# A change to a kernel

A Trainium2 kernel in Tile for eight cores. Each change is traced through the code before it is run; then its result is given, and at the end why.

## The inputs

From the reference program:

~~~python
kernel_name = 'mk_cond_seq_d1_seqx_r4_0dc797'
~~~

The reference program's inputs, by name, type and shape, before any split over the cores:

~~~text
x: bfloat16 [32, 64, 288]
cond_1152: bfloat16 [32, 288]
L0_cond_w_adaln: bfloat16 [288, 1728]
L0_cond_b_adaln: bfloat16 [1728]
L0_cond_w_qkv: bfloat16 [288, 864]
L0_cond_b_qkv: bfloat16 [864]
L0_cond_w_proj: bfloat16 [288, 288]
L0_cond_b_proj: bfloat16 [288]
L0_cond_w_gate: bfloat16 [288, 4]
L0_cond_w1: bfloat16 [4, 288, 1152]
L0_cond_b1: bfloat16 [4, 1152]
L0_cond_w2: bfloat16 [4, 1152, 288]
L0_cond_b2: bfloat16 [4, 288]
~~~

## The kernel

This version passes the check below.

~~~python
import concourse.bass as bass
import concourse.tile as tile
from concourse import mybir
from concourse.kernels.custom_comms.operand import get_peer_info
from concourse.libnrt import ArmIdentity
from concourse.masks import make_identity
F32 = mybir.dt.float32
BF16 = mybir.dt.bfloat16
ALU = mybir.AluOpType
ACTF = mybir.ActivationFunctionType
AX = mybir.AxisListType
ENG = mybir.EngineType
C = 288
KC = 96
NH = 16
HD = 18
NE = 4
H = 1152
NCH = H // 128
EPS = 1e-6
def input_shard_spec():
    return {
        "x": (("core_a", "core_b", "hbm"), None, None),
        "cond_1152": (("core_a", "core_b", "hbm"), None),
    }
def free_ap(ap, dims):
    return bass.AP(ap.tensor, ap.offset, [list(ap.ap[0])] + [list(d) for d in dims])
def rows(k):
    return KC + 1 if k == 2 else KC
def kernel(tc: tile.TileContext, ins: dict, outs: list) -> None:
    nc = tc.nc
    x_d, cond_d = ins["x"], ins["cond_1152"]
    wa_d, ba_d = ins["L0_cond_w_adaln"], ins["L0_cond_b_adaln"]
    wq_d, bq_d = ins["L0_cond_w_qkv"], ins["L0_cond_b_qkv"]
    wp_d, bp_d = ins["L0_cond_w_proj"], ins["L0_cond_b_proj"]
    wg_d = ins["L0_cond_w_gate"]
    w1_d, b1_d = ins["L0_cond_w1"], ins["L0_cond_b1"]
    w2_d, b2_d = ins["L0_cond_w2"], ins["L0_cond_b2"]
    out = outs[0]
    groups = [list(range(8))]
    TT = range(2)
    def split(ap):
        return ap.rearrange("(k p) n -> p k n", p=KC)
    with (
        tc.sbuf_pool(name="const", bufs=1) as cp,
        tc.sbuf_pool(name="work", bufs=2) as wk,
        tc.sbuf_pool(name="hid", bufs=2) as hp,
        tc.psum_pool(name="psA", bufs=3) as psA,
        tc.psum_pool(name="psS", bufs=1) as psS,
        tc.psum_pool(name="psW", bufs=1) as psW,
    ):
        cond = cp.tile([4, C], BF16, name="cond")
        nc.scalar.dma_start(out=cond[:], in_=cond_d[:, :])
        x_sb = cp.tile([128, 2, C], BF16, name="x_sb")
        nc.sync.dma_start(
            out=x_sb[:],
            in_=x_d.rearrange("b n c -> (b n) c").rearrange("(t p) c -> p t c", p=128),
        )
        wa = cp.tile([KC + 1, 3, 6 * C], BF16, name="wa")
        wq = cp.tile([KC + 1, 3, 3 * C], BF16, name="wq")
        wp = cp.tile([KC + 1, 3, C], BF16, name="wp")
        wg = cp.tile([128, 3, NE], BF16, name="wg")
        b2 = cp.tile([128, C], BF16, name="b2")
        b1r = cp.tile([NE * NCH, 128], BF16, name="b1r")
        w1 = [cp.tile([128, 2, H], BF16, name=f"w1_{e}") for e in range(NE)]
        w1r = cp.tile([128, NE, 2, 128], BF16, name="w1r")
        w1s = cp.tile([128, 128], BF16, name="w1s")
        w2 = [cp.tile([128, NCH, C], BF16, name=f"w2_{e}") for e in range(NE)]
        nc.sync.dma_start(out=wa[0:KC, :, 0 : 2 * C], in_=split(wa_d[:, 0 : 2 * C]))
        nc.scalar.dma_start(out=wq[0:KC], in_=split(wq_d[:, :]))
        nc.sync.dma_start(out=wa[KC : KC + 1, 2, :], in_=ba_d[:].unsqueeze(0))
        nc.sync.dma_start(out=wq[KC : KC + 1, 2, :], in_=bq_d[:].unsqueeze(0))
        nc.sync.dma_start(out=wa[0:KC, :, 2 * C : 6 * C], in_=split(wa_d[:, 2 * C : 6 * C]))
        nc.sync.dma_start(out=wp[0:KC], in_=split(wp_d[:, :]))
        nc.sync.dma_start(out=wp[KC : KC + 1, 2, :], in_=bp_d[:].unsqueeze(0))
        warm = cp.tile([128, 128], BF16, name="warm")
        nc.vector.memset(warm[:], 0.0)
        ident = cp.tile([128, 128], BF16, name="ident")
        make_identity(nc, ident[:])
        nhalf = cp.tile([128, 1], F32, name="nhalf")
        nc.gpsimd.memset(nhalf[:], -0.5)
        hT = cp.tile([KC + 1, 3, 256], BF16, name="hT")
        oT = cp.tile([KC + 1, 3, 256], BF16, name="oT")
        nT = cp.tile([128, 3, 256], BF16, name="nT")
        sT = cp.tile([KC + 1, 3, 4], BF16, name="sT")
        for z in (sT, hT, oT):
            nc.vector.memset(z[KC : KC + 1, 2, :], 1.0)
        vaug = cp.tile([128, 4, NH, HD + 1], BF16, name="vaug")
        nc.gpsimd.memset(vaug[:, :, :, HD : HD + 1], 1.0)
        nc.vector.memset(wg[:], 0.0)
        nc.vector.memset(b2[:], 0.0)
        cwp = [cp.tile([128, 128], BF16, name=f"cwp{t}") for t in TT]
        l8 = [cp.tile([128, 8], F32, name=f"l8_{t}") for t in TT]
        for t in TT:
            nc.vector.memset(cwp[t][:], 0.0)
            nc.vector.memset(l8[t][:], -3e38)
        for e in range(NE):
            nc.sync.dma_start(out=w1[e][:], in_=w1_d[e, 0:256, :].rearrange("(k p) n -> p k n", p=128))
            if e == 0:
                for i in range(4):
                    for jj in range(2):
                        c0 = jj * 512 + i * 128
                        nc.sync.dma_start(
                            out=w1r[32 * i : 32 * i + 32, :, jj, :],
                            in_=w1_d[:, 256:288, c0 : c0 + 128].rearrange("e r c -> r e c"),
                        )
                for f in range(NE):
                    nc.sync.dma_start(out=w1s[32 * f : 32 * f + 32, :], in_=w1_d[f, 256:288, 1024:1152])
                nc.sync.dma_start(out=wg[:, 0:2, :], in_=wg_d[0:256, :].rearrange("(k p) n -> p k n", p=128))
                nc.sync.dma_start(out=wg[0:32, 2, :], in_=wg_d[256:288, :])
                nc.sync.dma_start(out=b1r[:], in_=b1_d.rearrange("e (j c) -> (e j) c", c=128))
                nc.sync.dma_start(out=b2[0:NE, :], in_=b2_d[:, :])
            nc.sync.dma_start(out=w2[e][:], in_=w2_d[e].rearrange("(k p) n -> p k n", p=128))
        every = [cp.tile([128, 8, C], BF16, name=f"every{t}") for t in TT]
        res = [cp.tile([128, C], BF16, name=f"res{t}") for t in TT]
        def bank(shape, dtype, name, tag="big"):
            return {"b": psA, "w": psW}.get(tag[0], psS).tile(shape, dtype, name=name, tag=tag)
        def keep_warm(n):
            wps = bank([128, 128], F32, "wps", "w")
            for _ in range(n):
                nc.tensor.matmul(wps[:], lhsT=warm[:], rhs=warm[:], start=True, stop=True)
        def mod_cols(name, P, wcol):
            ps = psA.tile([P, 2, 3, 4], F32, name=name, tag="big")
            for q in range(2):
                for cc in range(3):
                    for k in range(3):
                        nc.tensor.matmul(
                            ps[:, q, cc, :],
                            lhsT=wcol(q, cc, k),
                            rhs=sT[0 : rows(k), k, :],
                            start=(k == 0),
                            stop=(k == 2),
                        )
            sh = cp.tile([P, 3, 4], F32, name=name + "_sh")
            sc = cp.tile([P, 3, 4], F32, name=name + "_sc")
            nc.vector.tensor_scalar(sc[:], ps[:, 1], 1.0, None, op0=ALU.add)
            nc.vector.tensor_copy(sh[:], ps[:, 0])
            return sh, sc
        def layernorm_stats(src, tag, between=None):
            st = wk.tile([128, 6], F32, name="st_" + tag, tag="st_" + tag)
            nc.vector.bn_stats(st[:], src)
            mv = wk.tile([128, 2], F32, name="mv_" + tag, tag="mv_" + tag)
            nc.vector.bn_aggr(mv[:], st[:])
            if between is not None:
                between()
            ve = wk.tile([128, 1], F32, name="ve_" + tag, tag="ve_" + tag)
            nc.vector.tensor_scalar(ve[:], mv[:, 1:2], EPS, None, op0=ALU.add)
            rs = wk.tile([128, 1], F32, name="rs_" + tag, tag="rs_" + tag)
            nc.gpsimd.tensor_tensor(rs[:], ve[:], nhalf[:], op=ALU.pow)
            return mv, rs
        def layernorm_apply(src, stats, tag, wide):
            mv, rs = stats
            xh = wk.tile([128, 384 if wide else C], BF16, name="xh_" + tag, tag="xh_" + tag)
            nc.vector.tensor_scalar(xh[:, 0:C], src, mv[:, 0:1], rs[:], op0=ALU.subtract, op1=ALU.mult)
            if wide:
                nc.vector.tensor_copy(
                    xh[:, C:384].rearrange("p (r c) -> p r c", r=3),
                    xh[:, 256:C].unsqueeze(1).broadcast_to([128, 3, 32]),
                )
            return xh
        def transposed(src, kc=KC, tag="big"):
            ps = bank([kc, 3, 128], BF16, "tp", tag)
            for k in range(3):
                nc.tensor.transpose(ps[:, k, :], src[:, k * kc : (k + 1) * kc], ident[:])
            return ps
        def transposed2(src, kc, tags):
            pa = bank([kc, 2, 128], BF16, "tpa", tags[0])
            pb = bank([kc, 1, 128], BF16, "tpb", tags[1])
            for k in (2, 0, 1):
                o = pb[:, 0] if k == 2 else pa[:, k]
                nc.tensor.transpose(o, src[:, k * kc : (k + 1) * kc], ident[:])
            return pa, pb
        def modulate(ps, t, dst, sh, sc):
            kc = sh.shape[0]
            pa, pb = ps
            for k in (2, 0, 1):
                for b in range(2):
                    o = dst[0:kc, k, t * 128 + b * 64 : t * 128 + b * 64 + 64]
                    i = (pb[:, 0] if k == 2 else pa[:, k])[:, b * 64 : b * 64 + 64]
                    c, h = sc[:, k, 2 * t + b : 2 * t + b + 1], sh[:, k, 2 * t + b : 2 * t + b + 1]
                    if k == 2:
                        nc.scalar.activation(o, i, ACTF.Identity, scale=c, bias=h)
                    else:
                        nc.vector.tensor_scalar(o, i, c, h, op0=ALU.mult, op1=ALU.add)
        x1 = [cp.tile([128, C], F32, name=f"x1_{t}") for t in TT]
        gm = [cp.tile([128, 2, C], F32, name=f"gm{t}") for t in TT]
        cols = [slice(t * 128, (t + 1) * 128) for t in TT]
        wqp = cp.tile([KC + 1, 3, 2 * NH * 32], BF16, name="wqp")
        def repack(k, copy):
            copy(
                wqp[0 : rows(k), k].rearrange("p (h d) -> p h d", d=32),
                free_ap(wq[0 : rows(k), k, 0:1], [[HD, 2 * NH], [1, 32]]),
            )
        srep = cp.tile([KC + 1, 3, 4, 64], BF16, name="srep")
        wam = cp.tile([KC + 1, 3, 2, 4, 32], BF16, name="wam")
        b1c = cp.tile([128, NE * NCH], F32, name="b1c")
        qk = {}
        gps_ = []
        vps, sps_, P, pps, PT, ops_, oS, n2, pj_, tg_ = {}, {}, {}, {}, {}, {}, {}, {}, {}, {}
        def project_qk(t, part, copy):
            ps = psA.tile([128, 4, 128], F32, name="qk", tag="big")
            for g in range(4):
                c0 = part * 512 + g * 128
                for k in range(3):
                    nc.tensor.matmul(
                        ps[:, g, :],
                        lhsT=wqp[0 : rows(k), k, c0 : c0 + 128],
                        rhs=hT[0 : rows(k), k, cols[t]],
                        start=(k == 0),
                        stop=(k == 2),
                    )
            dst = wk.tile([128, 4, 128], BF16, name=f"qk{part}", tag=f"qk{part}")
            if copy is None:
                nc.scalar.copy(dst[:, 0:2], ps[:, 0:2])
                nc.vector.tensor_copy(dst[:, 2:4], ps[:, 2:4])
            else:
                copy(dst[:], ps[:])
            qk[t, part] = dst
        for i in range(4):
            P[i] = cp.tile([128, 2, 4, 64], BF16, name=f"P{i}")
        negm = wk.tile([128, 4, 8], BF16, name="negm")
        def scores(t):
            if t == 0:
                for i in range(4):
                    sps_[i] = psS.tile([128, 2, 4, 64], F32, name=f"s{i}", tag=f"s{i}")
            for g in range(4):
                for i in range(4):
                    for bb in range(2):
                        nc.tensor.matmul(
                            sps_[i][64 * bb : 64 * bb + 64, t, g, :],
                            lhsT=qk[t, 0][32 * i : 32 * i + HD, g, 64 * bb : 64 * bb + 64],
                            rhs=qk[t, 1][32 * i : 32 * i + HD, g, 64 * bb : 64 * bb + 64],
                            start=(t == 0 and g == 0),
                            stop=False,
                            skip_group_check=True,
                            tile_position=(32 * i, 64 * bb),
                        )
        def row_max(i):
            nc.vector.tensor_reduce(
                negm[:, i, :], sps_[i][:].rearrange("p t g k -> p (t g) k"), axis=AX.X, op=ALU.max, negate=True
            )
        def softmax(i):
            nc.tensor.matmul(
                sps_[i][:].rearrange("p t g k -> p (t g) k"),
                lhsT=ident[:],
                rhs=negm[:, i, :].unsqueeze(2).broadcast_to([128, 8, 64]),
                start=False,
                stop=True,
                skip_group_check=True,
            )
            nc.scalar.activation(P[i][:], sps_[i][:], ACTF.Exp, scale=float(HD) ** -0.5)
        def values(b):
            ps = psA.tile([128, NH, HD], F32, name="vps", tag="big")
            for k in range(3):
                for dup in range(2):
                    nc.tensor.matmul(
                        ps[64 * dup : 64 * dup + 64].rearrange("p h d -> p (h d)"),
                        lhsT=hT[0 : rows(k), k, b * 64 : b * 64 + 64],
                        rhs=wq[0 : rows(k), k, 2 * C : 3 * C],
                        start=(k == 0),
                        stop=(k == 2),
                        tile_position=(0, 64 * dup),
                    )
            nc.scalar.copy(vaug[:, b, :, 0:HD], ps[:])
        def wcol2(q, cc, k):
            if cc < 2:
                c0 = (3 + q) * C + cc * 128
                return wa[0 : rows(k), k, c0 : c0 + 128]
            return wam[0 : rows(k), k, q].rearrange("p r c -> p (r c)")
        def gate_mod(t, q, copy):
            j = (2, 5)[q]
            ps = psA.tile([128, C], F32, name="gps", tag="big")
            for k in range(3):
                nc.tensor.matmul(
                    ps[:],
                    lhsT=srep[0 : rows(k), k, 2 * t : 2 * t + 2].rearrange("p b n -> p (b n)"),
                    rhs=wa[0 : rows(k), k, j * C : (j + 1) * C],
                    start=(k == 0),
                    stop=(k == 2),
                )
            if copy is None:
                gps_.append(ps)
            else:
                copy(gm[t][:, q], ps[:])
        def preload_gelu():
            d = wk.tile([1, 1], F32, name="d")
            nc.scalar.activation(d[:], warm[0:1, 0:1], ACTF.Gelu_apprx_tanh)
        for t in TT:
            PT[t] = wk.tile([128, 8, 128], BF16, name="PT", tag="PT")
        def flip(t, half):
            ps = bank([128, 4, 128], BF16, "pps", "big" if half == 0 else f"s{t}")
            pps[t, half] = ps
            for u in range(4):
                i, gp = 2 * half + u // 2, u % 2
                nc.tensor.transpose(
                    ps[:, u, :], P[i][:, t, 2 * gp : 2 * gp + 2, :].rearrange("p g k -> p (g k)"), ident[:]
                )
        def flip_copy(t, half, copy):
            copy(PT[t][:, 4 * half : 4 * half + 4], pps[t, half][:])
        def mix(t, half):
            if half == 0:
                ops_[t] = [
                    bank([128, 8, HD + 1], F32, f"ops{h2}", f"s{2 + h2}" if t == 0 else "big") for h2 in range(2)
                ]
            ops = ops_[t]
            for j in range(4 * half, 4 * half + 4):
                i, gp = j // 2, j % 2
                for h2 in range(2):
                    for bb in range(2):
                        nc.tensor.matmul(
                            ops[h2][64 * bb : 64 * bb + 64, j, :],
                            lhsT=PT[t][64 * h2 : 64 * h2 + 64, j, 64 * bb : 64 * bb + 64],
                            rhs=vaug[64 * h2 : 64 * h2 + 64, 2 * t + bb, 8 * gp + 4 * h2 + i, :],
                            start=True,
                            stop=True,
                            skip_group_check=True,
                            tile_position=(64 * h2, 64 * bb),
                        )
        def normalise(t):
            o_sb = wk.tile([128, NH, HD], BF16, name="o_sb", tag="o_sb")
            oS[t] = o_sb
            o_v = o_sb[:].rearrange("p (gp h2 i) d -> p h2 i gp d", gp=2, h2=2, i=4)
            ops = ops_[t]
            r = wk.tile([128, 2, 8, 1], F32, name="r", tag="r")
            for h2 in range(2):
                nc.vector.reciprocal(r[:, h2], ops[h2][:, :, HD : HD + 1])
            for h2 in range(2):
                nc.vector.tensor_tensor(
                    o_v[:, h2],
                    ops[h2][:, :, 0:HD].rearrange("p (i gp) d -> p i gp d", gp=2),
                    r[:, h2].rearrange("p (i gp) d -> p i gp d", gp=2).broadcast_to([128, 4, 2, HD]),
                    op=ALU.mult,
                )
        def turn(t):
            ps = transposed(oS[t][:].rearrange("p h d -> p (h d)"), KC, ("big", "s0")[t])
            nc.scalar.copy(oT[0:KC, :, cols[t]], ps[:])
        def project(t):
            pj = bank([128, C], F32, "pj", f"s{1 + t}")
            for k in range(3):
                nc.tensor.matmul(
                    pj[:],
                    lhsT=oT[0 : rows(k), k, cols[t]],
                    rhs=wp[0 : rows(k), k, :],
                    start=(k == 0),
                    stop=(k == 2),
                )
            pj_[t] = pj
        def residual(t):
            t2 = wk.tile([128, C], F32, name="t2", tag="t1")
            nc.vector.tensor_tensor(t2[:], pj_[t][:], gm[t][:, 0], op=ALU.mult)
            nc.vector.tensor_tensor(x1[t][:], t2[:], x_sb[:, t, :], op=ALU.add)
        cwT = [wk.tile([128, 128], BF16, name=f"cwT{t}", tag=f"cwT{t}") for t in TT]
        cwb = cp.tile([128, NE, 256], BF16, name="cwb")
        def logits(t):
            lg = bank([128, NE], F32, "lg", "w")
            for k in range(3):
                nc.tensor.matmul(lg[:], lhsT=nT[:, k, cols[t]], rhs=wg[:, k, :], start=(k == 0), stop=(k == 2))
            nc.vector.tensor_copy(l8[t][:, 0:NE], lg[:])
        def gates(t):
            l = l8[t]
            m8 = wk.tile([128, 8], F32, name="m8", tag="m8")
            nc.vector.max(m8[:], l[:])
            nm = wk.tile([128, 1], F32, name="nm", tag="nm")
            nc.vector.tensor_scalar(nm[:], m8[:, 0:1], m8[:, 1:2], -0.5, op0=ALU.add, op1=ALU.mult)
            tg = wk.tile([128, NE], F32, name="tg", tag="tg")
            nc.scalar.activation(tg[:], l[:, 0:NE], ACTF.Tanh, bias=nm[:])
            tg_[t] = m8, tg
        def weights(t):
            l = l8[t]
            m8, tg = tg_[t]
            nc.vector.tensor_scalar(tg[:], tg[:], 0.5, 0.5, op0=ALU.mult, op1=ALU.add)
            nc.vector.scalar_tensor_tensor(
                cwp[t][:, 0:NE], l[:, 0:NE], m8[:, 1:2], tg[:], op0=ALU.is_ge, op1=ALU.mult
            )
        def gate_rows(t, step):
            if step == 0:
                cps = bank([128, 128], BF16, "cps", "w")
                nc.tensor.transpose(cps[:], cwp[t][:], ident[:])
                nc.vector.tensor_copy(cwT[t][:], cps[:])
                return
            bps = psA.tile([128, NE, 128], F32, name="bps", tag="big")
            for e in range(NE):
                nc.tensor.matmul(
                    bps[:, e, :], lhsT=ident[:, e : e + 1].broadcast_to([128, 128]), rhs=cwT[t][:],
                    start=True, stop=True, skip_group_check=True,
                )
            nc.vector.tensor_copy(cwb[:, :, cols[t]], bps[:])
        def bias_cols():
            ps = psA.tile([128, NE * NCH], BF16, name="b1ps", tag="big")
            nc.tensor.transpose(ps[:], b1r[:], ident[0 : NE * NCH, 0 : NE * NCH])
            nc.vector.tensor_copy(b1c[:], ps[:])
        with tc.manual_schedule(engines={ENG.PE, ENG.DVE, ENG.Activation, ENG.Pool}):
            V, A = nc.vector.tensor_copy, nc.scalar.copy
            keep_warm(32)
            th = wk.tile([4, C], F32, name="th")
            nc.scalar.activation(th[:], cond[:], ACTF.Tanh, scale=0.5)
            sl = wk.tile([4, C], BF16, name="sl")
            st1 = [layernorm_stats(x_sb[:, 0, :], "a0")]
            nc.vector.scalar_tensor_tensor(sl[:], th[:], 1.0, cond[:], op0=ALU.add, op1=ALU.mult)
            slps = psA.tile([KC, 3, 4], BF16, name="slps", tag="big")
            for k in range(3):
                nc.tensor.transpose(slps[:, k, :], sl[:, k * KC : (k + 1) * KC], ident[0:4, 0:4])
            def halve():
                nc.vector.tensor_scalar(sT[0:KC], slps[:], 0.5, None, op0=ALU.mult)
            st1.append(layernorm_stats(x_sb[:, 1, :], "a1", halve))
            keep_warm(8)
            repack(0, A)
            xh1 = [layernorm_apply(x_sb[:, t, :], st1[t], f"a{t}", False) for t in TT]
            repack(2, nc.gpsimd.tensor_copy)
            repack(1, V)
            nc.gpsimd.tensor_copy(srep[0:KC], sT[0:KC].unsqueeze(3).broadcast_to([KC, 3, 4, 64]))
            nc.gpsimd.memset(srep[KC : KC + 1, 2], 1.0)
            for k in range(3):
                nc.gpsimd.tensor_copy(
                    wam[0 : rows(k), k],
                    free_ap(wa[0 : rows(k), k, 3 * C + 256 : 3 * C + 257], [[C, 2], [0, 4], [1, 32]]),
                )
            sh1, sc1 = mod_cols(
                "m1", KC, lambda q, cc, k: wa[0 : rows(k), k, q * C + cc * KC : q * C + (cc + 1) * KC]
            )
            tp = [transposed2(xh1[t], KC, (f"s{2 * t}", f"s{2 * t + 1}")) for t in TT]
            for t in TT:
                modulate(tp[t], t, hT, sh1, sc1)
            keep_warm(18)
            project_qk(0, 0, A)
            project_qk(0, 1, V)
            project_qk(1, 0, A)
            keep_warm(2)
            scores(0)
            project_qk(1, 1, A)
            values(0)
            keep_warm(4)
            scores(1)
            values(1)
            for i in range(4):
                row_max(i)
            softmax(0)
            values(2)
            softmax(1)
            keep_warm(6)
            softmax(2)
            for t in TT:
                flip(t, 0)
            flip_copy(0, 0, V)
            flip_copy(1, 0, V)
            softmax(3)
            values(3)
            gate_mod(0, 0, None)
            for t in TT:
                flip(t, 1)
            flip_copy(0, 1, V)
            flip_copy(1, 1, A)
            A(gm[0][:, 0], gps_.pop()[:])
            mix(0, 0)
            mix(0, 1)
            sh2, sc2 = mod_cols("m2", 128, wcol2)
            mix(1, 0)
            mix(1, 1)
            normalise(0)
            normalise(1)
            gate_mod(1, 0, None)
            keep_warm(8)
            turn(0)
            A(gm[1][:, 0], gps_.pop()[:])
            keep_warm(8)
            turn(1)
            preload_gelu()
            project(0)
            residual(0)
            st2 = {0: layernorm_stats(x1[0][:], "b0")}
            bias_cols()
            keep_warm(4)
            project(1)
            residual(1)
            n2[0] = layernorm_apply(x1[0][:], st2[0], "b0", True)
            st2[1] = layernorm_stats(x1[1][:], "b1")
            gate_mod(0, 1, A)
            gate_mod(1, 1, A)
            keep_warm(20)
            tp2 = transposed2(n2[0], 128, ("s3", "s0"))
            modulate(tp2, 0, nT, sh2, sc2)
            n2[1] = layernorm_apply(x1[1][:], st2[1], "b1", True)
            keep_warm(18)
        with tc.collective(replica_groups=groups, shared_outs=[every[0][:], every[1][:]], sems=2) as cc:
            def octet(e):
                return [(e, j, j % 4, j // 4) for j in range(8)]
            plan = [
                (octet(0), 0, 128),
                (octet(0), 128, 256),
                (octet(1), 0, 256),
                (octet(2), 0, 256),
                (octet(3), 0, 256),
                ([(e, 8, e, 0) for e in range(NE)], 0, 256),
            ]
            def hidden(group, hooks={}):
                units, c0, c1 = group
                n = c1 - c0
                slots = max(u[3] for u in units) + 1
                banks = [psS.tile([128, slots, n], F32, name=f"hps{i}", tag=f"s{i}") for i in range(4)]
                for e, j, i, s_ in units:
                    lhsT = w1s[32 * i : 32 * i + 32, :] if j == 8 else w1r[32 * i : 32 * i + 32, e, s_, :]
                    nc.tensor.matmul(
                        banks[i][:, s_, :], lhsT=lhsT, rhs=nT[32 * i : 32 * i + 32, 2, c0:c1],
                        start=(s_ == 0), stop=False, skip_group_check=True, tile_position=(32 * i, 0),
                    )
                hs = [hp.tile([128, slots, n], BF16, name=f"hs{i}", tag=f"hs{i}") for i in range(4)]
                if -1 in hooks:
                    hooks[-1]()
                for b_ in range(4):
                    mine = [u for u in units if u[2] == b_]
                    for e, j, i, s_ in mine:
                        for k in range(2):
                            nc.tensor.matmul(
                                banks[i][:, s_, :], lhsT=w1[e][:, k, j * 128 : (j + 1) * 128], rhs=nT[:, k, c0:c1],
                                start=False, stop=(k == 1), skip_group_check=True,
                            )
                    for e, j, i, s_ in mine:
                        g = e * NCH + j
                        nc.scalar.activation(
                            hs[i][:, s_, :], banks[i][:, s_, :], ACTF.Gelu_apprx_tanh, bias=b1c[:, g : g + 1]
                        )
                    if b_ in hooks:
                        hooks[b_]()
                return hs
            def weigh(group, hs):
                units, c0, c1 = group
                n = c1 - c0
                slots = max(u[3] for u in units) + 1
                hw = [hp.tile([128, slots, n], BF16, name=f"hw{i}", tag=f"hw{i}") for i in range(4)]
                for e, j, i, s_ in units:
                    if s_ == slots - 1:
                        nc.vector.tensor_tensor(
                            hw[i][:], hs[i][:], cwb[:, e : e + 1, c0:c1].broadcast_to([128, slots, n]), op=ALU.mult
                        )
                return {(e, j): hw[i][:, s_, :] for e, j, i, s_ in units}
            acc = []
            left = [NE * NCH, NE * NCH]
            def expert_out(t, group, got):
                units, c0, c1 = group
                if not (c0 <= 128 * t < c1):
                    return
                o0 = 128 * t - c0
                for e, j, i, s_ in sorted(units, key=lambda u: (u[2], u[3])):
                    left[t] -= 1
                    nc.tensor.matmul(
                        acc[t][:], lhsT=got[e, j][:, o0 : o0 + 128], rhs=w2[e][:, j, :],
                        start=False, stop=(left[t] == 0),
                    )
            def finish(t):
                tmp = wk.tile([128, C], F32, name="tmp", tag="tmp")
                nc.vector.tensor_tensor(tmp[:], acc[t][:], gm[t][:, 1], op=ALU.mult)
                nc.vector.tensor_tensor(res[t][:], tmp[:], x1[t][:], op=ALU.add)
            arms = {int(a.logical): a for a in (ArmIdentity(k, n=128) for k in range(128))}
            out_v = out.rearrange("b n c -> (b n) c").rearrange("(r t p) c -> p r t c", r=8, t=2)
            def send(t):
                for arm in tc.SwitchCoreId([ENG.Pool, ENG.SP], n=128):
                    rank = arm.logical % 8
                    root = arms[arm.logical - rank]
                    if rank != 0:
                        peer = get_peer_info(arm.pa, root.pa)
                        cc.remote_dma(
                            every[t][:, rank, :],
                            res[t][:],
                            remote_sem=cc.sems[t],
                            pid=peer.peer_pid,
                            routing_id=peer.peer_routing_id,
                            dma_engine_mask=peer.peer_dma_mask,
                        )
                    else:
                        total = 0
                        for r in range(1, 8):
                            src = arms[arm.logical + r]
                            total += bin(get_peer_info(src.pa, arm.pa).peer_dma_mask).count("1")
                        if t == 0:
                            cc.wait_entry_barrier(synchronizes=[every[0][:], every[1][:]])
                        nc.sync.dma_start(out=out_v[:, 0, t, :], in_=res[t][:])
                        cc.wait_inc(cc.sems[t], total, acquire=[every[t][:]])
                        nc.sync.dma_start(out=out_v[:, 1:8, t, :], in_=every[t][:, 1:8, :])
            def open_acc(t):
                a_ = psA.tile([128, C], F32, name=f"acc{t}", tag="big")
                nc.tensor.matmul(a_[:], lhsT=cwT[t][:], rhs=b2[:], start=True, stop=False)
                acc.append(a_)
            V = nc.vector.tensor_copy
            with tc.manual_schedule(engines={ENG.PE, ENG.DVE, ENG.Activation}):
                tp2 = [None]
                def flip_second():
                    tp2[0] = transposed2(n2[1], 128, ("big", "big"))
                logits(0)
                def second():
                    flip_second()
                    weights(0)
                    modulate(tp2[0], 1, nT, sh2, sc2)
                hs = [hidden(plan[0], {-1: lambda: gates(0), 0: second})]
                gate_rows(0, 0)
                keep_warm(10)
                gate_rows(0, 1)
                logits(1)
                hs.append(hidden(plan[1], {-1: lambda: gates(1)}))
                got = [weigh(plan[0], hs[0])]
                weights(1)
                open_acc(0)
                expert_out(0, plan[0], got[0])
                gate_rows(1, 0)
                gate_rows(1, 1)
                open_acc(1)
                got.append(weigh(plan[1], hs[1]))
                for n in range(2, 6):
                    h = hidden(plan[n])
                    got.append(weigh(plan[n], h))
                    for t in TT:
                        if n < 5:
                            expert_out(t, plan[n - 1], got[n - 1])
                for t in TT:
                    for n in (4, 5):
                        expert_out(t, plan[n], got[n])
                    finish(t)
                    send(t)
~~~

## The check

Each version is built for the chip and then run in the instruction-level simulator with its race detector on. The run must end, and the outputs must be finite and agree with the reference within bounds. A version can fail by a data race, a semaphore race, a deadlock, NaN or inf, wrong values, a read of memory that it has not written, or a refusal by the build. The simulator fills memory that was never written with NaN and refuses most reads of bytes that still belong to an earlier tile. Tile gives a tile its slot at its first write; tiles of one tag take their slots in the order in which the code first writes them, while other ready work may be reordered; a deadlock over slots is found when the kernel is built.

## Change 1, to the kernel above

~~~diff
--- before.py
+++ after.py
@@ -44,7 +44,7 @@
     with (
         tc.sbuf_pool(name="const", bufs=1) as cp,
         tc.sbuf_pool(name="work", bufs=2) as wk,
-        tc.sbuf_pool(name="hid", bufs=2) as hp,
+        tc.sbuf_pool(name="hid", bufs=3) as hp,
         tc.psum_pool(name="psA", bufs=3) as psA,
         tc.psum_pool(name="psS", bufs=1) as psS,
         tc.psum_pool(name="psW", bufs=1) as psW,
@@ -61,14 +61,17 @@
         wp = cp.tile([KC + 1, 3, C], BF16, name="wp")
         wg = cp.tile([128, 3, NE], BF16, name="wg")
         b2 = cp.tile([128, C], BF16, name="b2")
+        b1q = cp.tile([128, 2, 2, 128], BF16, name="b1q")
+        ones = cp.tile([128, 128], BF16, name="ones")
+        nc.vector.memset(ones[:], 1.0)
         b1r = cp.tile([NE * NCH, 128], BF16, name="b1r")
         w1 = [cp.tile([128, 2, H], BF16, name=f"w1_{e}") for e in range(NE)]
         w1r = cp.tile([128, NE, 2, 128], BF16, name="w1r")
         w1s = cp.tile([128, 128], BF16, name="w1s")
         w2 = [cp.tile([128, NCH, C], BF16, name=f"w2_{e}") for e in range(NE)]
+        nc.scalar.dma_start(out=wa[KC : KC + 1, 2, :], in_=ba_d[:].unsqueeze(0))
         nc.sync.dma_start(out=wa[0:KC, :, 0 : 2 * C], in_=split(wa_d[:, 0 : 2 * C]))
-        nc.scalar.dma_start(out=wq[0:KC], in_=split(wq_d[:, :]))
-        nc.sync.dma_start(out=wa[KC : KC + 1, 2, :], in_=ba_d[:].unsqueeze(0))
+        nc.sync.dma_start(out=wq[0:KC], in_=split(wq_d[:, :]))
         nc.sync.dma_start(out=wq[KC : KC + 1, 2, :], in_=bq_d[:].unsqueeze(0))
         nc.sync.dma_start(out=wa[0:KC, :, 2 * C : 6 * C], in_=split(wa_d[:, 2 * C : 6 * C]))
         nc.sync.dma_start(out=wp[0:KC], in_=split(wp_d[:, :]))
@@ -104,6 +107,11 @@
                             out=w1r[32 * i : 32 * i + 32, :, jj, :],
                             in_=w1_d[:, 256:288, c0 : c0 + 128].rearrange("e r c -> r e c"),
                         )
+                for i in range(4):
+                    nc.sync.dma_start(
+                        out=b1q[32 * i : 32 * i + 1],
+                        in_=b1_d[0:2, 0:1024].rearrange("e (jj i c) -> i e jj c", jj=2, i=4)[i : i + 1],
+                    )
                 for f in range(NE):
                     nc.sync.dma_start(out=w1s[32 * f : 32 * f + 32, :], in_=w1_d[f, 256:288, 1024:1152])
                 nc.sync.dma_start(out=wg[:, 0:2, :], in_=wg_d[0:256, :].rearrange("(k p) n -> p k n", p=128))
@@ -137,8 +145,12 @@
             nc.vector.tensor_copy(sh[:], ps[:, 0])
             return sh, sc
         def layernorm_stats(src, tag, between=None):
+            return layernorm_end(layernorm_begin(src, tag), tag, between)
+        def layernorm_begin(src, tag):
             st = wk.tile([128, 6], F32, name="st_" + tag, tag="st_" + tag)
             nc.vector.bn_stats(st[:], src)
+            return st
+        def layernorm_end(st, tag, between=None):
             mv = wk.tile([128, 2], F32, name="mv_" + tag, tag="mv_" + tag)
             nc.vector.bn_aggr(mv[:], st[:])
             if between is not None:
@@ -288,7 +300,7 @@
         for t in TT:
             PT[t] = wk.tile([128, 8, 128], BF16, name="PT", tag="PT")
         def flip(t, half):
-            ps = bank([128, 4, 128], BF16, "pps", "big" if half == 0 else f"s{t}")
+            ps = bank([128, 4, 128], BF16, "pps", f"s{2 * half + t}")
             pps[t, half] = ps
             for u in range(4):
                 i, gp = 2 * half + u // 2, u % 2
@@ -300,7 +312,7 @@
         def mix(t, half):
             if half == 0:
                 ops_[t] = [
-                    bank([128, 8, HD + 1], F32, f"ops{h2}", f"s{2 + h2}" if t == 0 else "big") for h2 in range(2)
+                    bank([128, 8, HD + 1], F32, f"ops{h2}", ("big", "s1", "s3")[t * (1 + h2)]) for h2 in range(2)
                 ]
             ops = ops_[t]
             for j in range(4 * half, 4 * half + 4):
@@ -332,10 +344,10 @@
                     op=ALU.mult,
                 )
         def turn(t):
-            ps = transposed(oS[t][:].rearrange("p h d -> p (h d)"), KC, ("big", "s0")[t])
+            ps = transposed(oS[t][:].rearrange("p h d -> p (h d)"), KC, ("s0", "s1")[t])
             nc.scalar.copy(oT[0:KC, :, cols[t]], ps[:])
         def project(t):
-            pj = bank([128, C], F32, "pj", f"s{1 + t}")
+            pj = bank([128, C], F32, "pj", ("s2", "big")[t])
             for k in range(3):
                 nc.tensor.matmul(
                     pj[:],
@@ -425,69 +437,63 @@
             project_qk(0, 0, A)
             project_qk(0, 1, V)
             project_qk(1, 0, A)
-            keep_warm(2)
             scores(0)
             project_qk(1, 1, A)
             values(0)
-            keep_warm(4)
             scores(1)
-            values(1)
             for i in range(4):
                 row_max(i)
+            values(1)
+            sh2, sc2 = mod_cols("m2", 128, wcol2)
             softmax(0)
             values(2)
             softmax(1)
-            keep_warm(6)
+            gate_mod(0, 0, None)
             softmax(2)
+            softmax(3)
             for t in TT:
                 flip(t, 0)
             flip_copy(0, 0, V)
-            flip_copy(1, 0, V)
-            softmax(3)
+            flip(0, 1)
+            flip_copy(0, 1, V)
             values(3)
-            gate_mod(0, 0, None)
-            for t in TT:
-                flip(t, 1)
-            flip_copy(0, 1, V)
+            A(gm[0][:, 0], gps_.pop()[:])
+            flip(1, 1)
+            flip_copy(1, 0, A)
             flip_copy(1, 1, A)
-            A(gm[0][:, 0], gps_.pop()[:])
             mix(0, 0)
             mix(0, 1)
-            sh2, sc2 = mod_cols("m2", 128, wcol2)
+            normalise(0)
+            gate_mod(1, 0, None)
+            turn(0)
             mix(1, 0)
             mix(1, 1)
-            normalise(0)
+            A(gm[1][:, 0], gps_.pop()[:])
             normalise(1)
-            gate_mod(1, 0, None)
-            keep_warm(8)
-            turn(0)
-            A(gm[1][:, 0], gps_.pop()[:])
-            keep_warm(8)
-            turn(1)
+            project(0)
             preload_gelu()
-            project(0)
             residual(0)
             st2 = {0: layernorm_stats(x1[0][:], "b0")}
             bias_cols()
-            keep_warm(4)
+            turn(1)
             project(1)
             residual(1)
             n2[0] = layernorm_apply(x1[0][:], st2[0], "b0", True)
-            st2[1] = layernorm_stats(x1[1][:], "b1")
             gate_mod(0, 1, A)
             gate_mod(1, 1, A)
             keep_warm(20)
             tp2 = transposed2(n2[0], 128, ("s3", "s0"))
+            bn1 = layernorm_begin(x1[1][:], "b1")
             modulate(tp2, 0, nT, sh2, sc2)
-            n2[1] = layernorm_apply(x1[1][:], st2[1], "b1", True)
             keep_warm(18)
         with tc.collective(replica_groups=groups, shared_outs=[every[0][:], every[1][:]], sems=2) as cc:
             def octet(e):
                 return [(e, j, j % 4, j // 4) for j in range(8)]
             plan = [
                 (octet(0), 0, 128),
+                (octet(1), 0, 128),
                 (octet(0), 128, 256),
-                (octet(1), 0, 256),
+                (octet(1), 128, 256),
                 (octet(2), 0, 256),
                 (octet(3), 0, 256),
                 ([(e, 8, e, 0) for e in range(NE)], 0, 256),
@@ -497,11 +503,18 @@
                 n = c1 - c0
                 slots = max(u[3] for u in units) + 1
                 banks = [psS.tile([128, slots, n], F32, name=f"hps{i}", tag=f"s{i}") for i in range(4)]
+                early = n == 128
+                if early:
+                    for e, j, i, s_ in units:
+                        nc.tensor.matmul(
+                            banks[i][:, s_, :], lhsT=b1q[32 * i : 32 * i + 1, e, s_, :], rhs=ones[32 * i : 32 * i + 1, :],
+                            start=(s_ == 0), stop=False, skip_group_check=True, tile_position=(32 * i, 0),
+                        )
                 for e, j, i, s_ in units:
                     lhsT = w1s[32 * i : 32 * i + 32, :] if j == 8 else w1r[32 * i : 32 * i + 32, e, s_, :]
                     nc.tensor.matmul(
                         banks[i][:, s_, :], lhsT=lhsT, rhs=nT[32 * i : 32 * i + 32, 2, c0:c1],
-                        start=(s_ == 0), stop=False, skip_group_check=True, tile_position=(32 * i, 0),
+                        start=(s_ == 0 and not early), stop=False, skip_group_check=True, tile_position=(32 * i, 0),
                     )
                 hs = [hp.tile([128, slots, n], BF16, name=f"hs{i}", tag=f"hs{i}") for i in range(4)]
                 if -1 in hooks:
@@ -514,7 +527,9 @@
                                 banks[i][:, s_, :], lhsT=w1[e][:, k, j * 128 : (j + 1) * 128], rhs=nT[:, k, c0:c1],
                                 start=False, stop=(k == 1), skip_group_check=True,
                             )
-                    for e, j, i, s_ in mine:
+                    if early:
+                        nc.scalar.activation(hs[b_][:], banks[b_][:], ACTF.Gelu_apprx_tanh)
+                    for e, j, i, s_ in mine if not early else ():
                         g = e * NCH + j
                         nc.scalar.activation(
                             hs[i][:, s_, :], banks[i][:, s_, :], ACTF.Gelu_apprx_tanh, bias=b1c[:, g : g + 1]
@@ -586,32 +601,41 @@
                 def flip_second():
                     tp2[0] = transposed2(n2[1], 128, ("big", "big"))
                 logits(0)
-                def second():
-                    flip_second()
-                    weights(0)
-                    modulate(tp2[0], 1, nT, sh2, sc2)
-                hs = [hidden(plan[0], {-1: lambda: gates(0), 0: second})]
+                hs = [hidden(plan[0], {1: lambda: gates(0)})]
+                st2[1] = layernorm_end(bn1, "b1")
+                weights(0)
                 gate_rows(0, 0)
-                keep_warm(10)
-                gate_rows(0, 1)
-                logits(1)
-                hs.append(hidden(plan[1], {-1: lambda: gates(1)}))
+                n2[1] = layernorm_apply(x1[1][:], st2[1], "b1", True)
+                hs.append(hidden(plan[1], {0: lambda: gate_rows(0, 1), 2: flip_second}))
+                modulate(tp2[0], 1, nT, sh2, sc2)
                 got = [weigh(plan[0], hs[0])]
-                weights(1)
                 open_acc(0)
                 expert_out(0, plan[0], got[0])
+                logits(1)
+                got.append(weigh(plan[1], hs[1]))
+                hs.append(hidden(plan[2], {0: lambda: gates(1)}))
+                weights(1)
                 gate_rows(1, 0)
+                expert_out(0, plan[1], got[1])
                 gate_rows(1, 1)
+                hs.append(hidden(plan[3]))
                 open_acc(1)
-                got.append(weigh(plan[1], hs[1]))
-                for n in range(2, 6):
+                for n in (2, 3):
+                    got.append(weigh(plan[n], hs[n]))
+                expert_out(1, plan[2], got[2])
+                for n in (4, 5, 6):
                     h = hidden(plan[n])
                     got.append(weigh(plan[n], h))
-                    for t in TT:
-                        if n < 5:
-                            expert_out(t, plan[n - 1], got[n - 1])
-                for t in TT:
-                    for n in (4, 5):
-                        expert_out(t, plan[n], got[n])
-                    finish(t)
-                    send(t)
+                    if n == 4:
+                        expert_out(1, plan[3], got[3])
+                    else:
+                        expert_out(0, plan[n - 1], got[n - 1])
+                        if n == 6:
+                            expert_out(0, plan[6], got[6])
+                            finish(0)
+                            send(0)
+                            expert_out(1, plan[4], got[4])
+                expert_out(1, plan[5], got[5])
+                expert_out(1, plan[6], got[6])
+                finish(1)
+                send(1)
~~~

### Trace

**Step 1. The hunks in order.**
- `hid` goes from `bufs=2` to `bufs=3` (tags hs0–3, hw0–3).
- New const tiles `b1q` [128,2,2,128] and `ones` [128,128]. The `wa` bias row moves to the scalar queue and `wq` to sync.
- Four DMAs write rows 0, 32, 64, 96 of `b1q`.
- `layernorm_stats` splits into begin and end.
- `flip`, `mix`, `turn` and `project` take other PSUM tags.
- The attention block is reordered; several `keep_warm` calls go.
- `plan` grows to seven groups, four of them 128 columns wide.
- `hidden` adds K=1 bias matmuls and one wide Gelu when `early`.
- The expert loop is rewritten with new hooks and a new order of accumulation.

**Step 2. SBUF space.** Each hs or hw slot is at most 2·256·2 = 1024 B, so eight tags with one more buffer add 8 KiB. `b1q` adds 1024 B and `ones` 256 B. The large const tiles (`wa` 10368, `w1` 18432, `w2` 20736, `every` 9216, and so on) come to about 100 KiB, far under about 208 KiB. Space is no concern.

**Step 3. Does `b1q` hold the right bias, and is every byte read written?** The source `"e (jj i c) -> i e jj c"` with jj=2, i=4 puts b1[e, (4·jj+i)·128+c] in row 32i at [e, jj, c]. `octet` gives i=j%4 and s_=j//4, so j=4·s_+i. For j=6, i=2, s_=1: row 64, entry [e,1], chunk 6. The read `b1q[32 * i : 32 * i + 1, e, s_, :]` touches only the DMA-written row. `early` holds only for plans 0–3, where e is 0 or 1, the range loaded. `ones` is memset over all partitions. Source and destination shapes are both [1,2,2,128].

**Step 4. Are the bias matmuls legal, and do they accumulate properly?** Both operands start at partition 32i with K=1, and `tile_position=(32 * i, 0)` matches that. The output is [128,128] fp32 inside bank i. For bank 0: j=0 has start=True, which clears the whole bank's bits and writes slot 0; j=4 has start=False and finds clear bits, so it overwrites slot 1. The `w1r` matmuls then have `start=(s_ == 0 and not early)`, False, and add on set bits in both slots. The Trainium skill (PSUM) describes exactly this use of one `first_mm` per bank with disjoint columns. Would different row tiles share a bank? Bank i gets only row tile i before the full-height matmuls, which is the same partition of work for the bias and remainder parts.

**Step 5. The wide Gelu.** `hs[b_][:]` and `banks[b_][:]` are both [128,2,128]. All of `mine` has i=b_, and its four k matmuls precede it. Bias is already in PSUM, so omitting `bias=` loses nothing. The late groups still use `b1c`, written by `bias_cols`. `mine if not early else ()` parses as the iterable. Values agree.

**Step 6. PSUM tags in attention: can a slot wait close a cycle?** For psS, flips take s0, s1, s2, s3 for (0,0), (1,0), (0,1), (1,1), by `f"s{2 * half + t}"`. All four Exp reads of `sps_` precede them in ACT order. Then `turn(0)` takes s0 after DVE `flip_copy(0, 0)`. `mix(1,0)` takes index t·(1+h2) = 1, 2, so s1 and s3, after both ACT copies. `project(0)` takes s2 after `flip_copy(0, 1)`. `turn(1)` takes s1 after `normalise(1)`, which stands before `residual(0)` on DVE. `tp2` takes s3 (freed by `normalise(1)`) and s0 (freed by the `turn(0)` copy).

For psA with three slots: values(1), m2, values(2), gps(0), values(3), ops×2, gps(1), b1ps, pj(1), gm, gm. values(3) reuses m2's slot, freed by DVE copies placed before `flip_copy(0, 0)`. The two ops tiles need values(2) and gps(0); ACT copies gps(0) right after values(3), whose matmuls are earlier on PE. gps(1) follows values(3). b1ps and pj(1) follow `normalise(0)`. The two gm tiles follow the gps(1) copy and the `b1c` copy. Every release comes from an instruction whose own inputs are earlier on PE, so no cycle forms.

**Step 7. `gps_` and `mix` data.** One append is popped before the next: gate_mod(0,0), pop, gate_mod(1,0), pop. `mix(0,*)` reads vaug b=0,1 and `mix(1,*)` b=2,3, all copied earlier. t=0 uses `"big"` twice, which gives two slots and thus two banks, so row tiles h2=0 and 1 stay apart.

**Step 8. Does `layernorm_end` in the second block starve?** Pool is absent from that schedule's engine set, yet `rs` is a Pool pow. Its input `ve` comes from `bn1`. DVE order is: logits copy, gates(0), aggr, ve, weights(0), cwT copy, `n2[1]`, cwb copy, modulate. Weights(0) waits for an ACT tanh placed after the Gelus of banks 0 and 1, whose matmuls are already issued. The cps transpose is before `flip_second` on PE. Could the pow land behind Pool's `send(0)`? `res[0]` depends through PE order on `hidden(plan[2])`, which needs nT's second half and thus the pow, so `send(0)` cannot be ready first. `n2[1]` is assigned before hook 2 reads it.

**Step 9. psA and psW in the experts.** psA: bps(0), tpb, tpa, acc0, bps(1), acc1. acc0 takes bps(0)'s slot after the cwb copy; bps(1) and acc1 take the transpose slots after modulate, which precedes logits(1). acc0 and acc1 stay; one slot remains. psW: lg, cps, lg, cps, each read by DVE before the next first write. This ordering holds.

**Step 10. hs and hw rotation.** hidden(3) needs hs0, freed by weigh(0); hidden(4) needs hs1; hidden(5) hs2; hidden(6) hs3: all weighed earlier. weigh(3) needs got0, used; weigh(4) needs got1, used after hidden(2); weigh(5) needs got2, used by `expert_out(1, plan[2], got[2])`; weigh(6) needs got3, used at n=4. Three buffers suffice.

**Step 11. Counts.** t=0 takes plans 0, 1, 4, 5, 6: 8+8+8+8+4 = 36. At n=5 the loop uses got[4], at n=6 got[5] and then got[6]. t=1 takes 2, 3, 4, 5, 6: 36. `left[t]` reaches 0 on the last. o0 is 0 for plans 0–3 and 128·t later. weigh(0), weigh(1) read cwb columns 0–127 after gate_rows(0,1); weigh(2) follows gate_rows(1,1).

**Step 12. Sends.** `send(0)` still follows `finish(0)` and precedes the t=1 remainder; semaphores, totals and the entry barrier are untouched. The moved loads only change queues; consumers wait on completion through Tile.

**Step 13. Weighing.** No fault has survived. The riskiest new access is the K=1 bias matmul that opens each bank in place of the remainder matmul; `start=(s_ == 0 and not early)` keeps the later matmul from discarding it. Second is the Pool pow outside the manual engine set, closed by the dependence of `res[0]` on it. The forecast is that the version builds and passes.

Verdict before the run: it passes the check (chance of passing: 85 in 100).

### Result

The version passed the check.

## Why change 1 passed

A near version deadlocked:

~~~text
concourse.bass_interp.DeadlockException: Deadlock detected!
Tile hw0_1219 (needed by I-1223, InstTensorTensor from kernel.py::547) is waiting for a slot of tag 'hw0' (without tag= or offset=, a tile's tag is its name) of pool 'hid' (bufs=2); all of that tag's slots are held by hw0_1123, hw0_1179.
If the tiles on a line above must be live at the same time, raise bufs= for their tag or give some of them another tag.
Core 0, ins I-1224, InstTensorTensor from kernel.py::547 deadlocked waiting for instruction I-1223, InstTensorTensor from kernel.py::547 to start in instruction I-1224
[cut]
~~~

From that version to this one:

~~~diff
--- before.py
+++ after.py
@@ -45,5 +45,5 @@
         tc.sbuf_pool(name="const", bufs=1) as cp,
         tc.sbuf_pool(name="work", bufs=2) as wk,
-        tc.sbuf_pool(name="hid", bufs=2) as hp,
+        tc.sbuf_pool(name="hid", bufs=3) as hp,
         tc.psum_pool(name="psA", bufs=3) as psA,
         tc.psum_pool(name="psS", bufs=1) as psS,
~~~

The version holds at the `hw` slots of the last group. At n == 6, `got.append(weigh(plan[n], h))` writes the seventh `hw0`. PE then meets `expert_out(0, plan[6], got[6])` before `expert_out(1, plan[4], got[4])`.

With `bufs=2` the two slots hold the tiles of `got[4]` and `got[5]`. The seventh tile needs the slot of `got[4]`, whose last reader, `expert_out(1, plan[4], got[4])`, stands on PE behind matmuls that wait for `got[6]`: a cycle. The message fits. `hw0_1219` waits while `hw0_1123` and `hw0_1179` hold all the slots. The message does not name the groups, but a recount does: with two slots the third to the sixth `hw0` each take a slot whose last reader stands earlier on PE than their own readers, so only the seventh can wait for ever, and the holders are the fifth and the sixth, `got[4]` and `got[5]`.

With `bufs=3` the seventh tile takes the slot of `got[3]`, last read by `expert_out(1, plan[3], got[3])` at n == 4, before `weigh(plan[6], h)`. No wait points forward.

The kernel before the change lived with two buffers because group 0 was used before the third `weigh`, and groups 1 to 3 were each used for every t they cover one group later, so `got[3]` was released before the sixth and last `weigh`; the last two groups, used after the loop, had no later `weigh` to make way for.

The rule fits the message and the check's statement on slots: when all of a tag's slots are held, a tile waits until an earlier holder's last use, here its last reader, is done.

The trace in hindsight. The forecast was right. Step 10 decided it: "weigh(6) needs got3, used at n=4" is the fact that `bufs=3` makes true, and with two buffers the slot would have been that of `got[4]`. Step 13 named the K=1 bias matmul and the Pool pow as the main risks and left the `hw` rotation out, though step 10 had closed it; the near version shows that the rotation was the tight place. The pass settles, for the checker only, the order of the Pool pow in step 8 and the PSUM rotation of steps 6 and 9. Whether the bias matmuls of step 4 behave so on a chip is not run.

To carry over. When a change splits the consumers of a pooled tile so that one reader moves behind a later group on the same in-order engine, count for each later first write which earlier tile must give up its slot, and check that its last reader comes before that write's own waiters.
